# A change to a kernel

A Trainium2 kernel in raw Bass. Each change is traced through the code before it is run; then its result is given, and at the end why.

## The inputs

From the reference program:

~~~python
kernel_name = 'mk_conv_attn_hybrid_d2_conv_nchw96_f8f633'
~~~

The reference program's inputs, by name, type and shape:

~~~text
x: float32 [8, 96, 64, 64]
L0_conv_ln1_g: float32 [96]
L0_conv_ln1_b: float32 [96]
L0_conv_skip_scale: float32 [96]
L0_conv_ln2_g: float32 [96]
L0_conv_ln2_b: float32 [96]
L0_conv_skip_scale2: float32 [96]
L0_conv_in_proj_w: float32 [384, 96]
L0_conv_conv2d_w: float32 [192, 1, 3, 3]
L0_conv_conv2d_b: float32 [192]
L0_conv_x_proj_w: float32 [4, 38, 192]
L0_conv_dt_projs_w: float32 [4, 192, 6]
L0_conv_dt_projs_b: float32 [4, 192]
L0_conv_A_logs: float32 [768, 16]
L0_conv_Ds: float32 [768]
L0_conv_out_norm_g: float32 [192]
L0_conv_out_norm_b: float32 [192]
L0_conv_out_proj_w: float32 [96, 192]
L0_conv_cab_w1: float32 [32, 96, 3, 3]
L0_conv_cab_b1: float32 [32]
L0_conv_cab_w2: float32 [96, 32, 3, 3]
L0_conv_cab_b2: float32 [96]
L0_conv_ca_w1: float32 [3, 96, 1, 1]
L0_conv_ca_b1: float32 [3]
L0_conv_ca_w2: float32 [96, 3, 1, 1]
L0_conv_ca_b2: float32 [96]
L1_attn_Wqkv: float32 [96, 288]
L1_attn_bqkv: float32 [288]
L1_attn_Wff: float32 [96, 96]
L1_attn_bff: float32 [96]
L1_ffn_W1: float32 [384, 96]
L1_ffn_b1: float32 [384]
L1_ffn_W2: float32 [96, 384]
L1_ffn_b2: float32 [96]
~~~

## The kernel

This version passes the check below. Parts that the changes do not touch are left out, as marked.

~~~python
import concourse.bass as bass
import numpy as np
from concourse import mybir
from contextlib import ExitStack
F32 = mybir.dt.float32
BF16 = mybir.dt.bfloat16
F16 = mybir.dt.float16
F8 = mybir.dt.float8e5
ALU = mybir.AluOpType
ACT = mybir.ActivationFunctionType
AX_X = mybir.AxisListType.X
NB, C, H, W = 8, 96, 64, 64
L = H * W
DI = 2 * C
DA = 128
DR = DI - DA
NS = 16
RANK = 6
# ... lines 19 to 24 stand in the diff
HID = 4 * C
MT = HID // 128
SQ3 = 3
EPS = 1e-5
CH = 512
NCH = L // CH
RPC = CH // W
SC = 1024
NSC = L // SC
PAD = W + 2
CRR = 16
CRC = CRR * W
CONVR = H // CRR
SLOTS = 2
# ... lines 39 to 51 left out
    at, cols = 0, {}
# ... lines 53 to 63 left out
def phase_columns():
    at, cols = 0, {}
    for name, shape in (("w_in", (512,)), ("w_x3", (NDIR, 3, XR3)), ("cab1", (3, C)), ("cab2", (3, C))):
# ... lines 67 to 69 left out
def setup_columns():
    at, cols = 0, {}
    for name, shape in (("conv_w", (9,)), ("a_log", (6, NS)), ("ds", (2, NDIR)), ("dt_w", (8, 128)), ("sel", (2, NS)), ("w1_t", (HID,)), ("w2_t", (MT, C))):
# ... lines 73 to 75 left out
def build(nc, x, weights, phase_weights, setup_weights, out, gate_dram, gn_dram):
    bc_dram = nc.dram_tensor("bc", (NDIR, 2, NS, L), F32, kind="Internal").ap()
# ... lines 78 to 82 left out
    def put(name, shape, dt):
        size = int(np.prod(shape[1:])) * (4 if dt == F32 else 2 if dt in (BF16, F16) else 1)
        t = nc.alloc_sbuf_tensor_at(name, shape, dt, offset=place[0])
        place[0] += (size + 31) // 32 * 32
        return t
    wt = put("wt", [128, n_cols], F32)
    conv_diag = put("conv_diag", [128, 9, 128], F32)
    sel = put("sel", [XR3, NS, 2 * 128], BF16)
    dt_w = put("dt_w", [XR3, 3, 8, 128], BF16)
# ... lines 92 to 94 left out
    w2_q = put("w2_q", [128, MT, C], F8)
    b1_q8 = put("b1_q8", [128, MT], F8)
    b2_q8 = put("b2_q8", [C, 1], F8)
# ... lines 98 to 104 stand in the diff
    KB16 = L * 4
    B0 = 6 * KB16
    PADB = (PAD * PAD * 4 + 31) // 32 * 32
    B1, B2, C0 = B0 + PADB, B0 + 2 * PADB, B0 + 3 * PADB
    def big(name, slot, parts=128):
        return at(name, [parts, L], F32, slot)
    def col(name, p=128, i=None):
        first, shape = cols[name]
        ap = wt[0:p, first:first + int(np.prod(shape))]
# ... lines 114 to 118 left out
    def phase_col(t, name, p=128):
        first, shape = pcols[name]
        first -= post_col if first >= post_col else x3_col if first >= x3_col else 0
        ap = t[0:p, first:first + int(np.prod(shape))]
# ... lines 123 to 127 left out
    def scol(t, name, p=128):
        first, shape = scols[name]
        ap = t[0:p, first:first + int(np.prod(shape))]
        return ap.rearrange("p (a b) -> p a b", a=shape[0]) if len(shape) == 2 else ap
    x_tok = at("x_tok", [128, GROUPS, C], F32, B2 + 1536)
    x_nat = big("x_nat", C0 + 512, C)
    w_in_sb = at("w_in_sb", [128, x3_col], F32, KB16)
    gn_t = big("gn_t", 2 * KB16, C)
    cen1 = big("cen1", 3 * KB16, C)
    sq1 = big("sq1", 0, C)
    rs1 = big("rs1", 5 * KB16, C)
    pad = [at(f"pad{i}", [128, PAD, PAD], F32, o) for i, o in enumerate((B0, B1))]
# ... lines 140 to 154 stand in the diff
    scan_place = iter(range(B0, B0 + 64 * KB4, KB4))
    def scan_buf(name, ring=None):
        first = [next(scan_place) for _ in range(ring or 1)][0]
        return at(name, [128, SC] if ring is None else [128, ring, SC], F32, first)
# ... lines 159 to 161 left out
    yrc = big("yrc", 0, DR)
    sqa = big("sqa", KB16)
    sqr = big("sqr", 2 * KB16, DR)
    rs = big("rs", 3 * KB16)
    gate_a2 = big("gate_a2", B0)
    gate_r2 = big("gate_r2", B1, DR)
    gn_2 = big("gn_2", B2, C)
    x1 = big("x1", KB16, C)
    cen2 = big("cen2", 2 * KB16, C)
    sq2 = big("sq2", 3 * KB16, C)
    rs2 = big("rs2", 0, C)
    cpad = at("cpad", [C, H + 2, W], F32, B0)
    hs = at("hs", [C, H + 2, W], F32, B1)
    cb = big("cb", 2 * KB16, C)
    side = big("side", 3 * KB16, C)
    x_nat2 = big("x_nat2", B2, C)
    small = at("small", [128, 128], F32, C0)
    post_w = at("post_w", [128, n_pcols - post_col], F32, C0 + 512)
    x2 = x1
    cen3 = big("cen3", 3 * KB16, C)
    sq3 = big("sq3", 0, C)
    rs3 = big("rs3", 5 * KB16, C)
    tn = big("tn", 4 * KB16, C + 1)
    kv = at("kv", [128, GROUPS, 2 * C], F32, B0)
    kv_m = at("kv_m", [C, C], F32, B2)
    m_sb = at("m_sb", [C, C], F32, B2 + 512)
    f_sb = at("f_sb", [C + 1, C], F32, B2 + 1024)
    x3 = big("x3", 2 * KB16, C)
    KB1 = CH * 2
    h16 = at("h16", [128, 2, MT, CH], F16, B0)
    h16b = at("h16b", [128, 2, MT, CH], F16, B0 + 6 * KB1)
    h8 = at("h8", [128, 2, MT, CH], F8, B0 + 12 * KB1)
    y16 = at("y16", [C, 2, CH], F16, B0 + 15 * KB1)
    y16b = at("y16b", [C, 2, CH], F16, B0 + 17 * KB1)
    q1 = at("q1", [C, 2, CH], F8, B0 + 19 * KB1)
    setup = at("setup", [128, n_scols], F32, 0)
    dt_r = at("dt_r", [XR3, 8, 128], F32, KB16)
    w_x3_sb = at("w_x3_sb", [128, post_col - x3_col], F32, 2 * KB16)
    with ExitStack() as ctx:
        ps2 = [ctx.enter_context(nc.psum_tensor(f"ps{i}", [128, SC], F32)) for i in range(4)]
        ps = [[t[:, s * CH:(s + 1) * CH] for s in range(SLOTS)] for t in ps2]
# ... lines 203 to 205 left out
        xi_mm xi_out xr_mm xr_out za_mm za_out zr_mm zr_out gn_stored gates_ready gates_stored
        conv_mm u_ready conv_r ur_ready xp_mm xp_hi xp_out xp_rest xp_mid xp_low
        parts_zero bc_stored parts_in
# ... lines 209 to 219 left out
        S = {n: ctx.enter_context(nc.semaphore(n)) for n in names}
# ... lines 221 to 228 left out
        with nc.Block() as block:
# ... lines 230 to 241 left out
            def _(dve):
# ... lines 243 to 246 left out
                for half in range(2):
                    nc.vector.tensor_copy(sel[:, :, half * 128:half * 128 + 128],
                                          scol(setup, "sel", XR3)[:, half, :].unsqueeze(2).broadcast_to([XR3, NS, 128]))
                src = scol(setup, "dt_w", XR3)
                nc.vector.tensor_copy(dt_w[:, 0, :, :], src).then_inc(S["setup_dve"], 1)
                dve.wait_ge(S["setup_dve"], 1)
                nc.vector.tensor_tensor(dt_r[:, :, :], src, dt_w[:, 0, :, :], ALU.subtract).then_inc(S["setup_dve"], 1)
                dve.wait_ge(S["setup_dve"], 2)
                nc.vector.tensor_copy(dt_w[:, 1, :, :], dt_r[:, :, :]).then_inc(S["setup_dve"], 1)
                dve.wait_ge(S["setup_dve"], 3)
                nc.vector.tensor_tensor(dt_w[:, 2, :, :], dt_r[:, :, :], dt_w[:, 1, :, :], ALU.subtract)
# ... lines 258 to 265 left out
                dve.wait_ge(S["setup_act"], 1)
                nc.vector.tensor_scalar(a_neg[:, :, :], a_neg[:, :, :], -1.0, None, ALU.mult)
                dve.wait_ge(S["setup_pool"], 1)
# ... lines 269 to 280 stand in the diff
        def ln_exp_tables(act):
            act.add_instruction(mybir.InstLoadActFuncSet(name=nc.get_next_instruction_name(),
                                                         act_func_set_id=LN_EXP_SET, ins=[], outs=[]))
        def sl(j):
            return slice(j * CH, (j + 1) * CH) if isinstance(j, int) else bass.ds(j * CH, CH)
        def rows(j, by=0):
            return slice(j * RPC + by, j * RPC + by + RPC) if isinstance(j, int) else bass.ds(j * RPC + by, RPC)
        def rc(ap):
            return ap.rearrange("p (r w) -> p r w", w=W)
        def staggered(*stages):
            for t in range(NCH + max(lag for lag, _ in stages)):
                for lag, stage in sorted(stages, key=lambda s: -s[0]):
                    if 0 <= t - lag < NCH:
                        stage(t - lag)
        def wait_free(eng, freed, j, slots=1):
            if j >= slots:
                eng.wait_ge(freed, j - slots + 1)
        def ln_sum(pe, j, src, ready, bank, freed, done):
            pe.wait_ge(ready, j + 1)
            wait_free(pe, freed, j)
            pe.matmul(bank[0:C, :], col("ones_c", C), src[0:C, sl(j)], start=True, stop=True).then_inc(done, 1)
        def ln_center(dve, j, src, bank, mean_mm, cen, centered):
            dve.wait_ge(mean_mm, j + 1)
            dve.tensor_tensor(cen[:, sl(j)], src[0:C, sl(j)], bank[0:C, :], ALU.subtract).then_inc(centered, 1)
# ... lines 305 to 307 left out
        def ln_root(act, j, bank, var_mm, root, logged, done, p=C):
# ... lines 309 to 315 left out
        def prep_a(img):
            bank = dict(zip(("turn0", "turn1", "mean", "za", "var", "zr", "xi", "xr"), sum(ps, [])))
            with nc.Block() as block:
                @block.sync
                def _(sp):
                    sp.dma_start(w_in_sb[:, :], phase_weights[:, 0:x3_col]).then_inc(S["w_in_loaded"], 16)
                    sp.wait_ge(S["gn_ready"], NCH)
                    sp.dma_start(gn_dram, gn_t[:, :]).then_inc(S["gn_stored"], 16)
# ... lines 324 to 328 left out
                def _(act):
# ... lines 330 to 340 left out
                    def z_out(j):
                        act.wait_ge(S["za_mm"], j + 1)
                        act.copy(gate_a[:, sl(j)], bank["za"]).then_inc(S["za_out"], 1)
                        act.wait_ge(S["zr_mm"], j + 1)
                        act.copy(gate_r[:, sl(j)], bank["zr"][0:DR, :]).then_inc(S["zr_out"], 1)
# ... lines 346 to 350 left out
                def _(dve):
                    for j in range(NCH):
                        dve.bn_stats(rs1[:, 8 * j:8 * j + 6], x_nat[:, sl(j)]).then_inc(S["gn_stats"], 1)
                    dve.wait_ge(S["gn_stats"], NCH)
# ... lines 355 to 357 left out
                    dve.tensor_tensor(rs1[:, 66:67], rs1[:, 64:65], bank["xi"][0:C, 0:1], ALU.subtract)\
# ... lines 359 to 392 left out
                def _(pe):
# ... lines 394 to 403 left out
                    def turn(j):
                        wait_free(pe, S["gn_scaled"], j, 2)
                        for q in range(4):
                            mm = pe.transpose(bank[f"turn{j % 2}"][0:C, q * 128:(q + 1) * 128], x_tok[:, 4 * j + q, :],
                                              col("ident"))
                        mm.then_inc(S["x_turned"], 1)
                    def in_proj(j):
                        pe.wait_ge(S["ln1_ready"], j + 1)
                        for name, lo, hi_ in (("xi", 0, 128), ("xr", 128, 256), ("za", 256, 384), ("zr", 384, 512)):
                            wait_free(pe, S[name + "_out"], j)
                            pe.matmul(bank[name], w_in[:, lo:hi_], cen1[:, sl(j)], start=True, stop=True)\
                              .then_inc(S[name + "_mm"], 1)
                    staggered((0, turn),
                              (1, lambda j: ln_sum(pe, j, gn_t, S["gn_ready"], bank["mean"], S["ln1_centered"],
                                                   S["ln1_mean_mm"])),
# ... lines 419 to 433 stand in the diff
                    sp.wait_ge(S["gates_ready"], NCH)
# ... lines 435 to 447 stand in the diff
                    for k in (1, 3):
                        pool.memset(parts[0:6 * NS, k, :], 0.0).then_inc(S["parts_zero"], 1)
                @block.tensor
                def _(pe):
                    with pe.Fori(0, NCH // SLOTS) as pair_of:
                        for s in range(SLOTS):
                            j = pair_of * SLOTS + s
                            pe.wait_ge(S["u_ready"], j + 1)
                            for t in range(9):
                                mm = pe.matmul(ps[0][s], conv_diag[:, t, :],
                                               pad[0][:, rows(j, t // 3), t % 3:t % 3 + W],
                                               start=(t == 0), stop=(t == 8))
                            mm.then_inc(S["conv_mm"], 1)
                    pe.wait_ge(S["u_ready"], NCH + SLOTS)
                    pe.wait_ge(S["ur_ready"], CONVR)
                    for i in range(2 * NCH):
                        o, j = divmod(i, NCH)
# ... lines 465 to 478 stand in the diff
                    act.sem_inc(S["u_ready"], SLOTS)
                    with act.Fori(0, NCH // SLOTS) as pair_of:
                        for s in range(SLOTS):
                            j = pair_of * SLOTS + s
# ... lines 483 to 489 left out
                        part = bass.ds(pair_of * CRC, CRC)
                        act.activation(ur[0:DR, part], conv_acc[0:DR, part], ACT.Silu,
                                       bias=col("conv_b", 128, 1)[0:DR, :])
# ... lines 493 to 506 stand in the diff
                        act.copy(mid[o][:, sl(j)], rest[:, i % SLOTS, :]).then_inc(S["xp_mid"], 1)
                    for i in range(2 * NCH + 1):
                        if i < 2 * NCH:
# ... lines 510 to 525 stand in the diff
                        acc = rc(conv_acc[:, bass.ds(j * CRC, CRC)])
                        for t in range(9):
                            tap = pad[1][:, bass.ds(j * CRR + t // 3, CRR), t % 3:t % 3 + W]
                            weight = col("conv_wr")[:, t:t + 1]
# ... lines 530 to 535 left out
                    def remainder(i):
                        o, j = divmod(i, NCH)
                        dve.wait_ge(S["xp_hi"], i + 1)
# ... lines 539 to 550 stand in the diff
                            remainder(i)
                        if i > 0:
                            lowest(i - 1)
        def scan():
            pb, pc, py = ps2[0:2], ps2[2], ps2[3]
            def chunk_at(T, c):
                return c if T < 3 else NSC - 1 - c
            def span(first, n):
                return slice(first, first + n)
            def chunk(t, T, at):
                if T % 3 == 1:
                    return t[:, :].rearrange("p (h w) -> p w h", w=W)[:, span(at * (SC // H), SC // H), :]
# ... lines 563 to 570 stand in the diff
                         ((g + 1) // NSC, (g + 1) % NSC) if g + 1 < 6 * NSC else None)
            def slot(g, n):
                return (g * NS + n) % RING
            def c_landed(T, c, n):
                before = sum(32 if t % 3 == 2 else 16 for t in range(T)) * (NSC * NS // CRING)
                return (c * (NS // CRING) + (n // CRING + 1)) * (32 if T % 3 == 2 else 16) + before
            def b_landed(T, c, i):
                before = sum(32 if t % 3 == 2 else 16 for t in range(T)) * (NSC * NP // BRING)
                return (c * (NP // BRING) + (i // BRING + 1)) * (32 if T % 3 == 2 else 16) + before
            with nc.Block() as block:
                @block.sync
                def _(sp):
                    def spread_row(T, at, kind, n, dst, landed):
                        if T % 3 < 2:
                            sp.dma_start(dst, bc_dram[2 * (T // 3) + kind, T % 3, n:n + 1, span(at * SC, SC)]
                                         .broadcast_to([128, SC])).then_inc(S[landed], 16)
                        else:
                            for h in range(2):
                                sp.dma_start(dst[DR * h:DR * h + DR, :],
                                             bc_dram[2 * (T // 3) + kind, h, n:n + 1, span(at * SC, SC)]
                                             .broadcast_to([DR, SC])).then_inc(S[landed], 16)
# ... lines 592 to 598 stand in the diff
                                spread_b(T, at, g, POOLED.index(n + B_AHEAD))
# ... lines 600 to 605 stand in the diff
                    for i in range(sum(m < B_AHEAD for m in POOLED)):
                        spread_b(0, 0, 0, i)
                    each_chunk(steps)
                @block.tensor
                def _(pe):
# ... lines 611 to 628 stand in the diff
                        if n == 0:
                            pe.wait_ge(S["y_taken"], g + CREDIT)
                        pe.wait_ge(S["weighted"], g * NS + n + 1 + CREDIT)
                        for q in range(2):
                            mm = pe.matmul(py[:, q * CH:(q + 1) * CH], col("ident"),
                                           state[:, slot(g, n), q * CH:(q + 1) * CH],
                                           start=(n == 0), stop=(n == NS - 1))
                        mm.then_inc(S["summed"], 1)
                    def steps(T, c, previous, following):
                        g = c + T * NSC
                        at = chunk_at(T, c)
                        for n in range(NS):
# ... lines 641 to 645 left out
                            elif previous:
                                add_up(g - 1, NS + n - LAG)
                            if n == PRE_AT and following:
# ... lines 649 to 654 stand in the diff
                    for n in range(NS - LAG, NS):
                        add_up(6 * NSC - 1, n)
                @block.scalar
                def _(act):
                    ln_exp_tables(act)
                    act.sem_inc(S["carried"], CREDIT)
                    def carry_on(T, g, n):
                        last = SC - 1 if T < 3 else 0
                        act.wait_ge(S["scanned"], g * NS + n + 1 + CREDIT)
                        act.copy(carry[:, n:n + 1], state[:, slot(g, n), last:last + 1]).then_inc(S["carried"], 1)
                    def softplus_abs(T, g):
                        bias = col("dt_b", 128, T)
                        act.wait_ge(S["pre_mm"], g + 1)
                        act.activation(zexp[:, :], pc[:, :], ACT.Abs, bias=bias).then_inc(S["dt_abs"], 1)
                    def softplus_relu(T, g):
                        act.activation(relu_v[:, :], pc[:, :], ACT.Relu, bias=col("dt_b", 128, T))\
# ... lines 671 to 674 left out
                    def softplus_one(g):
                        act.wait_ge(S["dt_exp"], g + 1)
                        act.wait_ge(S["dt_relu"], g + 1)
                        act.activation(pc[:, :], zexp[:, :], ACT.Identity, bias=col("one")).then_inc(S["dt_one"], 1)
                    def softplus_ln(g):
                        act.activation(log_z[:, :], zexp[:, :], ACT.Ln, bias=col("one")).then_inc(S["dt_ln"], 1)
                    def delta_out(g):
                        act.wait_ge(S["du_ready"], g + 1)
                        act.wait_ge(S["decayed"], g * NS)
                        act.copy(delta[:, :], pc[:, :]).then_inc(S["delta_ready"], 1)
                    def steps(T, c, previous, following):
                        g = c + T * NSC
                        for n in range(NS):
# ... lines 688 to 696 left out
                            if following:
                                if n == PRE_AT + 1:
                                    softplus_abs(following[0], g + 1)
                                if n == PRE_AT + 2:
                                    softplus_relu(following[0], g + 1)
# ... lines 702 to 714 left out
                    act.copy(delta[:, :], pc[:, :]).then_inc(S["delta_ready"], 1)
                    each_chunk(steps)
                    carry_on(5, 6 * NSC - 1, NS - 1)
                @block.vector
                def _(dve):
                    for q in ("scanned", "y_taken"):
                        dve.sem_inc(S[q], CREDIT)
                    def u_of(T, at):
                        return chunk(ur if T % 3 == 2 else ua, T, at)
                    def softplus_low(g):
                        dve.wait_ge(S["dt_one"], g + 1)
                        dve.scalar_tensor_tensor(pc[:, :], pc[:, :], 1.0, zexp[:, :], ALU.subtract, ALU.subtract)\
                           .then_inc(S["dt_low"], 1)
                    def softplus_high(g):
                        dve.wait_ge(S["dt_low"], g + 1)
                        dve.tensor_tensor(pc[:, :], relu_v[:, :], pc[:, :], ALU.subtract).then_inc(S["dt_high"], 1)
                    def softplus_sum(g):
                        dve.wait_ge(S["dt_high"], g + 1)
                        dve.wait_ge(S["dt_ln"], g + 1)
                        dve.tensor_tensor(pc[:, :], log_z[:, :], pc[:, :], ALU.add).then_inc(S["delta_sum"], 1)
                    def next_du(T, at, g):
                        dve.wait_ge(S["delta_sum"], g + 1)
                        dve.wait_ge(S["dbu_pooled"], g * NP + CREDIT)
# ... lines 738 to 743 stand in the diff
                            d = d_sum[:, 0:1] if T == 0 else d_sum[:, 1:2]
                            dve.scalar_tensor_tensor(y, u_of(T, at), d, py[:, :], ALU.mult, ALU.add)\
                               .then_inc(S["y_taken"], 1)
                        else:
                            dve.tensor_tensor(y, y, like(py[:, :], T), ALU.add).then_inc(S["y_taken"], 1)
                    def steps(T, c, previous, following):
                        g = c + T * NSC
                        before = (previous[0], chunk_at(*previous)) if previous else None
                        after = (following[0], chunk_at(*following)) if following else None
                        way = slice(None, None, 1 if T < 3 else -1)
# ... lines 754 to 789 left out
                    dve.tensor_tensor(du[:, :], pc[:, :], u_of(0, 0), ALU.mult).then_inc(S["du_ready"], 1)
                    each_chunk(steps)
                    take_y(5, 0, 6 * NSC - 1)
                @block.gpsimd
                def _(pool):
                    pool.sem_inc(S["weighted"], CREDIT)
                    pool.sem_inc(S["dbu_pooled"], CREDIT)
                    def times_b(T, c, i):
                        g = c + T * NSC
# ... lines 799 to 804 left out
                    def steps(T, c, previous, following):
                        g = c + T * NSC
# ... lines 807 to 814 left out
        def post_a(img):
            bank = dict(zip(("yr", "on_mean", "on_var", "out", "ln2_mean", "ln2_var", "cab1_0", "cab1_1"),
                            sum(ps, [])))
            with nc.Block() as block:
                @block.sync
                def _(sp):
# ... lines 821 to 824 left out
                    sp.wait_ge(S["x1_ready"], NCH)
                    sp.dma_start(x_nat2[:, :], img(xv)).then_inc(S["x_back"], 16)
                @block.tensor
                def _(pe):
                    first = cols["ident"][0] + DR
                    hi_ = wt[:, first:first + 128]
# ... lines 831 to 835 left out
                    def sum_192(j, a, r, name, ready, freed, done):
# ... lines 837 to 839 left out
                        pe.matmul(bank[name], col("ones_di", DR), r[:, sl(j)],
                                  start=False, stop=True).then_inc(done, 1)
                    def out_proj(j):
# ... lines 843 to 845 left out
                        pe.matmul(bank["out"][0:C, :], col("w_out", DR)[:, 1, :], yrc[:, sl(j)],
# ... lines 847 to 859 left out
                    def cab1(j):
                        pe.wait_ge(S["ln2_ready"], min(j + 2, NCH))
                        wait_free(pe, S["sides_out"], j, 2)
                        for t in range(3):
                            mm = pe.matmul(bank[f"cab1_{j % 2}"][0:C, :], phase_col(post_w, "cab1", C)[:, t, :],
                                           cpad[:, rows(j, t), :], start=(t == 0), stop=(t == 2))
                        mm.then_inc(S["cab1_mm"], 1)
# ... lines 867 to 872 left out
                    def cab2(j):
                        pe.wait_ge(S["gelu_out"], min(j + 2, NCH))
                        wait_free(pe, S["cb_out"], j, 2)
                        for t in range(3):
                            mm = pe.matmul(ps[0][j % 2][0:C, :], phase_col(post_w, "cab2", C)[:, t, :],
                                           hs[:, rows(j, t), :], start=(t == 0), stop=(t == 2))
                        mm.then_inc(S["cab2_mm"], 1)
                    staggered((0, cab1), (1, cab1_sum), (3, cab2))
                    pe.wait_ge(S["pooled"], NCH + 1)
# ... lines 882 to 887 left out
                def _(act):
                    ln_exp_tables(act)
                    def yr_copy(j):
                        act.wait_ge(S["yr_mm"], j + 1)
                        act.copy(yrc[:, sl(j)], bank["yr"][0:DR, :]).then_inc(S["yr_copied"], 1)
# ... lines 893 to 896 left out
                    def on_affine(j):
# ... lines 898 to 900 left out
                        act.activation(yrc[:, sl(j)], yrc[:, sl(j)], ACT.Identity, bias=col("on", DR)[:, 1, 1:2],
                                       scale=col("on", DR)[:, 1, 0:1]).then_inc(S["on_affine"], 1)
# ... lines 903 to 915 left out
                    def gelu(j):
                        act.wait_ge(S["side_mm"], j + 1)
                        for i in range(3):
                            dst, src = (slice(1, W), slice(0, W - 1)) if i == 0 else \
                                (slice(0, W), slice(0, W)) if i == 1 else (slice(0, W - 1), slice(1, W))
                            last = act.activation(hs[32 * i:32 * i + 32, rows(j, 1), dst],
                                                  rc(ps[2][j % 2][32 * i:32 * i + 32, :])[:, :, src],
# ... lines 923 to 930 left out
                    act.activation(small[0:SQ3, 17:18], ps[1][0][0:SQ3, 0:1], ACT.Relu, bias=col("ca1_b", SQ3),
                                   scale=1.0 / L).then_inc(S["ca1_out"], 1)
# ... lines 933 to 936 left out
                def _(pool):
                    pool.wait_ge(S["gated"], NCH)
# ... lines 939 to 942 left out
                def _(dve):
# ... lines 944 to 972 left out
                    dve.wait_ge(S["ln2_var_mm"], NCH)
# ... lines 974 to 976 left out
                    def sides(j):
                        dve.wait_ge(S["cab1_mm"], j + 1)
                        for i in range(3):
                            dst, src = (slice(1, W), slice(0, W - 1)) if i == 0 else \
# ... lines 981 to 989 left out
                    dve.wait_ge(S["pooled"], NCH)
                    dve.tensor_reduce(small[0:C, 16:17], small[0:C, 20:20 + NCH], AX_X, ALU.add)\
                       .then_inc(S["pooled"], 1)
        def post_b(img, b):
            bank = dict(zip(("t1_mean", "t1_var", "kv0", "kv1", "kvt", "m", "f"), sum(ps, [])))
            bank.update(zip(("attn", "t2_mean", "t2_var", "y", "h0", "h1", "h2"), sum(ps, [])))
            with nc.Block() as block:
# ... lines 997 to 1007 left out
                def _(pe):
                    def kv_proj(j):
                        pe.wait_ge(S["tn_ready"], j + 1)
                        for i in (2 * j, 2 * j + 1):
                            wait_free(pe, S["kv_copied"], i, 2)
                            for q in range(2):
                                t = 2 * i + q
                                mm = pe.matmul(bank[f"kv{i % 2}"][:, q * 2 * C:(q + 1) * 2 * C],
                                               tn[:, t * 128:(t + 1) * 128], col("w_kv", C + 1),
                                               start=True, stop=True)
                            mm.then_inc(S["kv_mm"], 1)
                    def kv_sum(j):
                        pe.wait_ge(S["kv_copied"], 2 * j + 2)
                        for t in range(4 * j, 4 * j + 4):
                            mm = pe.matmul(bank["kvt"][0:C, 0:C], kv[:, t, C:2 * C], kv[:, t, 0:C],
                                           start=(t == 0), stop=(t == GROUPS - 1))
                        if j == NCH - 1:
                            mm.then_inc(S["kvt_mm"], 1)
# ... lines 1026 to 1048 left out
                    def back(j):
                        pe.wait_ge(S["h_quant"], j + 1)
                        wait_free(pe, S["y_half"], j)
                        for m in range(MT):
                            mm = pe.matmul(bank["y"][0:C, :], w2_q[:, m, :], h8[:, j % 2, m, :],
                                           start=(m == 0), stop=(m == MT - 1))
                        mm.then_inc(S["y_mm"], 1)
# ... lines 1056 to 1062 left out
                def _(act):
# ... lines 1064 to 1075 left out
                    act.copy(m_sb[:, :], bank["m"][0:C, 0:C]).then_inc(S["m_out"], 1)
                    def half(j):
                        if j >= 2:
                            act.wait_ge(S["h_biased"], j - 1)
                        for m in range(MT):
                            act.wait_ge(S["h_mm"], j * MT + m + 1)
                            act.copy(h16[:, j % 2, m, :], bank[f"h{m}"]).then_inc(S["h_half"], 1)
# ... lines 1083 to 1088 left out
                    def y_half(j):
# ... lines 1090 to 1092 left out
                        act.copy(y16[:, j % 2, :], bank["y"][0:C, :]).then_inc(S["y_half"], 1)
# ... lines 1094 to 1101 left out
                def _(dve):
                    def weigh(j):
                        if j == 0:
                            dve.wait_ge(S["ca_ready"], 1)
                            dve.wait_ge(S["x1_skipped"], NCH)
# ... lines 1107 to 1160 left out
def pack(inputs):
# ... lines 1162 to 1168 left out
    def put(name, value, p0=0):
        t, (first, shape) = (wt, cols[name]) if name in cols else (wp, pcols[name]) if name in pcols else \
            (ws, scols[name])
        value = _np.asarray(value)
        t[p0:p0 + value.shape[0], first:first + int(_np.prod(shape))] = value.reshape(value.shape[0], -1)
# ... lines 1174 to 1190 left out
    for k in range(NDIR):
        half = slice(DR * (k % 2), DR * (k % 2) + DR)
        T, TR = 3 * (k // 2) + k % 2, 3 * (k // 2) + 2
        for p in range(3):
            dt0 = 6 * NS + p * RANK
            to_rows = [(k - k % 2 + i, (k % 2) * 3 * NS + p * NS, RANK + i * NS, NS) for i in range(2)]
# ... lines 1197 to 1245 left out
    row = _np.arange(XR3)
    part = _np.where(row < 6 * NS, row // NS % 3, (row - 6 * NS) // RANK)
# ... lines 1248 to 1271 left out
~~~

## The check

Each version is built for the chip and then run in the instruction-level simulator with its race detector on. The run must end, and the outputs must be finite and agree with the reference within bounds. A version can fail by a data race, a semaphore race, a deadlock, NaN or inf, wrong values, a read of memory that it has not written, or a refusal by the build. The simulator fills memory that was never written with NaN and refuses most reads of bytes that still belong to an earlier tile. The race detector takes semaphore waits and drains, with what follows from them, as order. Queue order serves between TensorE's matmuls and transposes, except in the row-tile case below; on another engine it does not order a compute instruction's write after an earlier compute instruction's read, whatever the distance. It also counts as data races, when nothing orders them, two engines on one PSUM bank and 32-partition quadrant, reads included; two matmuls from different row tiles of one tiling mode into one bank and quadrant; and two Pool instructions in which different Q7 cores both read or both write the same 16 partitions, the cores being counted from each operand's start partition. A wait on an engine's compute instruction covers its earlier compute instructions. Most reads of SBUF or PSUM bytes last written under another tensor's name are refused, padding included.

## Change 1, to the kernel above

~~~diff
--- before.py
+++ after.py
@@ -19,6 +19,8 @@
 XR3 = 3 * (RANK + 2 * NS)
 NDIR = 4
 DT0, C_ROW, XROWS = 2 * NS, 4 * NS, 6 * NS
+PIECE = DT0 + 2 * RANK
+LATE = 16
 GROUPS = 32
 HEADS = 6
 HD = C // HEADS
@@ -98,7 +100,7 @@
     b1_q = put("b1_q", [128, MT], F32)
     b2_q = put("b2_q", [C, 1], F32)
     carry = put("carry", [128, NS], F32)
-    w_xp = put("w_xp", [128, 3, XROWS], F32)
+    w_xp = put("w_xp", [128, 4, 128], F32)
     base = place[0]
     def at(name, shape, dt, offset):
         return nc.alloc_sbuf_tensor_at(name, shape, dt, offset=base + offset)
@@ -140,15 +142,17 @@
     gate_a = big("gate_a", B2)
     gate_r = big("gate_r", 4 * KB16, DR)
     gn_small = at("gn_small", [C, 64], F32, C0)
-    rest = at("rest", [DT0 + 2 * RANK, SLOTS, CH], F32, C0 + 512)
+    rest = at("rest", [PIECE, SLOTS, CH], F32, C0 + 512)
     ua = big("ua", 0)
     ur = big("ur", KB16)
     parts = at("parts", [XR3, NDIR, L], BF16, 2 * KB16)
     conv_acc = big("conv_acc", 5 * KB16)
-    xf = [big(f"xf{i}", o, XROWS) for i, o in enumerate((5 * KB16, B0))]
-    hi, mid, lo = ([at(f"{n}{i}", [DT0 + 2 * RANK, L], BF16, o) for i, o in enumerate(where)]
-                   for n, where in (("hi", (4 * KB16, B1 + KB16 // 2)), ("mid", (4 * KB16 + KB16 // 2, B2)),
-                                    ("lo", (B1, B2 + KB16 // 2))))
+    HALF = KB16 // 2
+    xf_nat = big("xf_nat", B0, XROWS)
+    xf_col = [at(f"xf_col{i}", [XROWS, L // 2], F32, o) for i, o in enumerate((C0 + 512 + 12288, 5 * KB16 + HALF))]
+    hi, mid, low = ([at(f"{n}{i}", [PIECE, L], BF16, o) for i, o in enumerate(where)]
+                    for n, where in (("hi", (B1, 4 * KB16)), ("mid", (B1 + HALF, 4 * KB16 + HALF)),
+                                     ("low", (C0 + 512 + 4096, 5 * KB16))))
     ya = big("ya", 4 * KB16)
     yr = big("yr", 5 * KB16)
     KB4 = SC * 4
@@ -269,12 +273,13 @@
                 w3 = phase_col(w_x3_sb, "w_x3")
                 for g in range(2):
                     for order in range(2):
-                        for i, lo_p, hi_p in ((order, 0, 128), (2, DR * order, DR * order + DR)):
+                        for i, src, lo_p, hi_p in ((order, order, 0, 128),
+                                                   (2 + order, 2, DR * order, DR * order + DR)):
                             for to, st, first, count in ((NS * g, 2 * g, 3 * NS * order, NS),
                                                          (C_ROW + NS * g, 2 * g + 1, 3 * NS * order, NS),
                                                          (DT0 + RANK * g, 2 * g + order, 6 * NS, RANK)):
                                 nc.vector.tensor_copy(w_xp[lo_p:hi_p, i, to:to + count],
-                                                      w3[lo_p:hi_p, st, i, first:first + count])
+                                                      w3[lo_p:hi_p, st, src, first:first + count])
             @block.gpsimd
             def _(pool):
                 pool.memset(w_xp[:, :, :], 0.0).then_inc(S["setup_pool"], 1)
@@ -419,15 +424,20 @@
                               (2, lambda j: ln_sum(pe, j, sq1, S["ln1_squared"], bank["var"], S["ln1_log"],
                                                    S["ln1_var_mm"])),
                               (4, in_proj))
+        def to_parts(eng, o, p, g, piece):
+            return eng.dma_start(parts[(3 * o + p) * NS:(3 * o + p + 1) * NS, 2 * g, :],
+                                 piece[o][NS * g:NS * g + NS, :])
+        def to_parts_dt(eng, o, p, g, piece):
+            return eng.dma_start(parts[6 * NS + p * RANK:6 * NS + (p + 1) * RANK, 2 * g + o, :],
+                                 piece[o][DT0 + RANK * g:DT0 + RANK * g + RANK, :])
+        def to_rows(eng, o, part, g, kind):
+            row = NS * g if kind == 0 else C_ROW + NS * g
+            if o == 0:
+                return eng.dma_start(bc_dram[2 * g + kind, 0], xf_nat[row:row + NS, :])
+            return eng.dma_start(bc_dram[2 * g + kind, 1, :, part * (L // 2):(part + 1) * (L // 2)],
+                                 xf_col[part][row:row + NS, :])
         def prep_b():
             xp_bank = [ps[2 + i // SLOTS][i % SLOTS] for i in range(2 * SLOTS)]
-            def stack(eng, o, p, piece, made):
-                eng.wait_ge(made, (o + 1) * NCH)
-                for g in range(2):
-                    eng.dma_start(parts[(3 * o + p) * NS:(3 * o + p + 1) * NS, 2 * g, :],
-                                  piece[o][NS * g:NS * g + NS, :]).then_inc(S["parts_in"], 16)
-                    eng.dma_start(parts[6 * NS + p * RANK:6 * NS + (p + 1) * RANK, 2 * g + o, :],
-                                  piece[o][DT0 + RANK * g:DT0 + RANK * g + RANK, :]).then_inc(S["parts_in"], 16)
             with nc.Block() as block:
                 @block.sync
                 def _(sp):
@@ -435,13 +445,29 @@
                     sp.dma_start(gate_dram[0:DA, :], gate_a[:, :]).then_inc(S["gates_stored"], 16)
                     sp.dma_start(gate_dram[DA:DI, :], gate_r[:, :]).then_inc(S["gates_stored"], 16)
                     sp.wait_ge(S["parts_zero"], 2)
-                    for o in range(2):
-                        stack(sp, o, 0, hi, S["xp_rest"])
-                        stack(sp, o, 2, lo, S["xp_low"])
+                    sp.wait_ge(S["xp_hi"], NCH)
+                    for g in range(2):
+                        to_parts(sp, 0, 0, g, hi).then_inc(S["parts_in"], 16)
+                        to_parts_dt(sp, 0, 0, g, hi).then_inc(S["parts_in"], 16)
+                    sp.wait_ge(S["xp_out"], NCH)
+                    for g in range(2):
+                        for kind in range(2):
+                            to_rows(sp, 0, 0, g, kind).then_inc(S["bc_stored"], 16)
+                    sp.wait_ge(S["xp_mid"], NCH)
+                    for g in range(2):
+                        to_parts(sp, 0, 1, g, mid).then_inc(S["parts_in"], 16)
+                        to_parts_dt(sp, 0, 1, g, mid).then_inc(S["parts_in"], 16)
+                    sp.wait_ge(S["xp_low"], NCH)
+                    for g in range(2):
+                        to_parts(sp, 0, 2, g, low).then_inc(S["parts_in"], 16)
+                        to_parts_dt(sp, 0, 2, g, low).then_inc(S["parts_in"], 16)
+                    sp.wait_ge(S["xp_out"], NCH + NCH // 2)
+                    for g in range(2):
+                        for kind in range(2):
+                            to_rows(sp, 1, 0, g, kind).then_inc(S["bc_stored"], 16)
                     sp.wait_ge(S["gates_stored"], 32)
-                    sp.wait_ge(S["gn_stored"], 16)
                     sp.wait_ge(S["bc_stored"], 8 * 16)
-                    sp.wait_ge(S["parts_in"], 24 * 16)
+                    sp.wait_ge(S["parts_in"], 12 * 16)
                 @block.gpsimd
                 def _(pool):
                     pool.wait_ge(S["gn_stored"], 16)
@@ -465,14 +491,13 @@
                         if i >= 2 * SLOTS:
                             pe.wait_ge(S["xp_rest"], i - 2 * SLOTS + 1)
                             pe.wait_ge(S["xp_out"], i - 2 * SLOTS + 1)
-                        out_ = xp_bank[i % (2 * SLOTS)][0:XROWS, :]
+                        out_ = xp_bank[i % (2 * SLOTS)]
                         if o == 0:
                             pe.matmul(out_, w_xp[:, 0, :], ua[:, sl(j)], start=True, stop=False)
                         else:
                             by_col = ua[:, :].rearrange("p (h w) -> p w h", w=W)[:, rows(j), :]
                             pe.matmul(rc(out_), w_xp[:, 1, :], by_col, start=True, stop=False)
-                        half = slice(DR * o, DR * o + DR)
-                        pe.matmul(out_, w_xp[half, 2, :], ur[half, sl(j)], start=False, stop=True)\
+                        pe.matmul(out_, w_xp[:, 2 + o, :], ur[:, sl(j)], start=False, stop=True)\
                           .then_inc(S["xp_mm"], 1)
                 @block.scalar
                 def _(act):
@@ -493,14 +518,14 @@
                         turned = ur[DR:128, :].rearrange("p (w h) -> p h w", h=H)[:, bass.ds(pair_of * CRR, CRR), :]
                         act.activation(turned, rc(conv_acc[DR:128, part]), ACT.Silu,
                                        bias=col("conv_b", 128, 1)[DR:128, :]).then_inc(S["ur_ready"], 1)
-                    act.wait_ge(S["gates_stored"], 32)
-                    act.wait_ge(S["gn_stored"], 16)
                     def take(i):
                         o, j = divmod(i, NCH)
+                        if i == NCH:
+                            act.wait_ge(S["gates_stored"], 32)
                         act.wait_ge(S["xp_mm"], i + 1)
-                        act.copy(hi[o][:, sl(j)], xp_bank[i % (2 * SLOTS)][0:DT0 + 2 * RANK, :])\
-                           .then_inc(S["xp_hi"], 1)
-                        act.copy(xf[o][:, sl(j)], xp_bank[i % (2 * SLOTS)][0:XROWS, :]).then_inc(S["xp_out"], 1)
+                        act.copy(hi[o][:, sl(j)], xp_bank[i % (2 * SLOTS)][0:PIECE, :]).then_inc(S["xp_hi"], 1)
+                        xf = xf_nat[:, sl(j)] if o == 0 else xf_col[j // 4][:, sl(j % 4)]
+                        act.copy(xf, xp_bank[i % (2 * SLOTS)][0:XROWS, :]).then_inc(S["xp_out"], 1)
                     def middle(i):
                         o, j = divmod(i, NCH)
                         act.wait_ge(S["xp_rest"], i + 1)
@@ -510,16 +535,6 @@
                             take(i)
                         if i > 0:
                             middle(i - 1)
-                        if i in (NCH, 2 * NCH):
-                            o = i // NCH - 1
-                            act.wait_ge(S["xp_out"], (o + 1) * NCH)
-                            for g in range(2):
-                                for kind, row in ((0, NS * g), (1, C_ROW + NS * g)):
-                                    act.dma_start(bc_dram[2 * g + kind, o], xf[o][row:row + NS, :])\
-                                       .then_inc(S["bc_stored"], 16)
-                            if o == 0:
-                                act.wait_ge(S["parts_zero"], 2)
-                            stack(act, o, 1, mid, S["xp_mid"])
                 @block.vector
                 def _(dve):
                     with dve.Fori(0, CONVR) as j:
@@ -539,12 +554,12 @@
                         dve.wait_ge(S["xp_out"], i + 1)
                         if i >= SLOTS:
                             dve.wait_ge(S["xp_low"], i - SLOTS + 1)
-                        dve.tensor_tensor(rest[:, i % SLOTS, :], xp_bank[i % (2 * SLOTS)][0:DT0 + 2 * RANK, :],
+                        dve.tensor_tensor(rest[:, i % SLOTS, :], xp_bank[i % (2 * SLOTS)][0:PIECE, :],
                                           hi[o][:, sl(j)], ALU.subtract).then_inc(S["xp_rest"], 1)
                     def lowest(i):
                         o, j = divmod(i, NCH)
                         dve.wait_ge(S["xp_mid"], i + 1)
-                        dve.tensor_tensor(lo[o][:, sl(j)], rest[:, i % SLOTS, :], mid[o][:, sl(j)], ALU.subtract)\
+                        dve.tensor_tensor(low[o][:, sl(j)], rest[:, i % SLOTS, :], mid[o][:, sl(j)], ALU.subtract)\
                            .then_inc(S["xp_low"], 1)
                     for i in range(2 * NCH + 1):
                         if i < 2 * NCH:
@@ -563,8 +578,8 @@
                 return t[:, span(at * SC, SC)]
             def like(t, T):
                 return t.rearrange("p (w h) -> p w h", h=H) if T % 3 == 1 else t
-            def part_cols(at, k, q):
-                return parts[:, k, span(at * SC + q * CH, CH)]
+            def part_cols(at, k, q, own=slice(0, XR3)):
+                return parts[own, k, span(at * SC + q * CH, CH)]
             def each_chunk(body):
                 for g in range(6 * NSC):
                     body(g // NSC, g % NSC, ((g - 1) // NSC, (g - 1) % NSC) if g > 0 else None,
@@ -592,7 +607,12 @@
                     def steps(T, c, previous, following):
                         g = c + T * NSC
                         at = chunk_at(T, c)
+                        if T == 0 and following[0] == 1:
+                            sp.wait_ge(S["bc_stored"], 12 * 16)
                         for n in range(NS):
+                            if g * NS + n < LATE // 2:
+                                late(2 * n)
+                                late(2 * n + 1)
                             sp.wait_ge(S["weighted"], g * NS + n - CRING + 1 + CREDIT)
                             spread_row(T, at, 1, n, c_sb[:, n % CRING, :], f"c_in_{n % CRING}")
                             if n + B_AHEAD in POOLED:
@@ -600,6 +620,13 @@
                             if n + B_AHEAD - NS in POOLED and following:
                                 spread_b(following[0], chunk_at(*following), g + 1,
                                          POOLED.index(n + B_AHEAD - NS))
+                    def late(i):
+                        if i < 4:
+                            to_rows(sp, 1, 1, i // 2, i % 2).then_inc(S["bc_stored"], 16)
+                        else:
+                            p = (i - 4) // 4
+                            which = to_parts if i % 2 == 0 else to_parts_dt
+                            which(sp, 1, p, i // 2 % 2, (hi, mid, low)[p]).then_inc(S["parts_in"], 16)
                     def spread_b(T, at, g, i):
                         sp.wait_ge(S["dbu_pooled"], g * NP + i - BRING + 1 + CREDIT)
                         spread_row(T, at, 0, POOLED[i], b_sb[:, i % BRING, :], f"b_in_{i % BRING}")
@@ -611,18 +638,20 @@
                     pe.sem_inc(S["summed"], CREDIT)
                     def spread(T, at, bank, n):
                         first = (0, 128, 64)[T % 3]
+                        own = slice(0, 3 * NS) if T == 0 else slice(0, XR3)
                         for q in range(2):
-                            mm = pe.matmul(bank[:, q * CH:(q + 1) * CH], sel[:, n, first:first + 128],
-                                           part_cols(at, 2 * (T // 3), q), start=True, stop=True)
+                            mm = pe.matmul(bank[:, q * CH:(q + 1) * CH], sel[own, n, first:first + 128],
+                                           part_cols(at, 2 * (T // 3), q, own), start=True, stop=True)
                         return mm
                     def pre_dt(T, at):
                         ways = [(2 * (T // 3) + T % 3,) * 2] if T % 3 < 2 else \
                             [(2 * (T // 3) + h, 4 + 2 * (T // 3) + h) for h in range(2)]
+                        own = slice(6 * NS, XR3) if T == 0 else slice(0, XR3)
                         for q in range(2):
                             for i, (k, w) in enumerate(ways):
                                 for p in range(3):
-                                    mm = pe.matmul(pc[:, q * CH:(q + 1) * CH], dt_w[:, p, w, :],
-                                                   part_cols(at, k, q), start=(i == 0 and p == 0),
+                                    mm = pe.matmul(pc[:, q * CH:(q + 1) * CH], dt_w[own, p, w, :],
+                                                   part_cols(at, k, q, own), start=(i == 0 and p == 0),
                                                    stop=(i == len(ways) - 1 and p == 2))
                         mm.then_inc(S["pre_mm"], 1)
                     def add_up(g, n):
@@ -649,6 +678,8 @@
                                 next_at = chunk_at(*following)
                                 pe.wait_ge(S["delta_ready"], g + 1)
                                 pe.wait_ge(S["du_ready"], g + 1)
+                                if g == NSC - 1:
+                                    pe.wait_ge(S["parts_in"], 24 * 16)
                                 pre_dt(following[0], next_at)
                     pre_dt(0, 0)
                     each_chunk(steps)
@@ -738,6 +769,9 @@
                         dve.tensor_tensor(like(du[:, :], T), like(pc[:, :], T), u_of(T, at), ALU.mult)\
                            .then_inc(S["du_ready"], 1)
                     def take_y(T, at, g):
+                        if g == 0:
+                            dve.wait_ge(S["parts_in"], 24 * 16)
+                            dve.wait_ge(S["bc_stored"], 12 * 16)
                         y = chunk(yr if T % 3 == 2 else ya, T, at)
                         dve.wait_ge(S["summed"], g * NS + NS + CREDIT)
                         if T in (0, 2):
~~~

### Trace

1. The hunks in order.
 - Constants `PIECE` = 32+12 = 44 and `LATE` = 16 are added.
 - `w_xp` grows from [128,3,96] to [128,4,128].
 - `xf`, `hi`, `mid` and `lo` get new places; `lo` becomes `low`; `xf_nat` and `xf_col` replace `xf`.
 - The setup copies give the remainder weights their own slots 2 and 3.
 - `to_parts` and `to_parts_dt` replace `stack`, and `to_rows` replaces ACT's `bc_dram` DMAs; SP now issues every such DMA.
 - In prep_b the counts drop to 8 (`bc_stored`) and 12 (`parts_in`) DMAs, and SP's `gn_stored` wait goes.
 - xp matmuls use all 128 columns and K=128. ACT's gate wait moves to `i == NCH`, and its `gn_stored` wait goes.
 - In scan, SP issues `late` DMAs, T=0 matmuls read partition slices, and PE, DVE and SP get new waits.

2. Layout. KB16 = 16384, B0 = 98304, PADB = 17440, B1 = 115744, B2 = 133184, C0 = 150624. `hi0` is B1..+8192 and `mid0` is +8192..+16384, inside pad1. `hi1` and `mid1` fill 65536..81920, which is gate_r and later `ya`. `low1` is 81920..90112 and `xf_col1` 90112..98304, which is conv_acc and later `yr`. `rest` ends at C0+4608, where `low0` begins (155232..163424); `xf_col0` is 163424..171616. No two live prep_b buffers overlap. The space total cannot be formed, since `n_cols` and the scan rings are left out; `w_xp` adds 2048-1152 = 896 bytes.

3. Weights. `pool.memset(w_xp[:, :, :], 0.0)` covers the wider tensor, and DVE waits `setup_pool` before copying. Slot 2 has only rows 0..63 filled, slot 3 only rows 64..127. Does the K=128 matmul on `ur[:, sl(j)]` mix the halves? The foreign half meets zero weights. All of `ur` is written before `pe.wait_ge(S["ur_ready"], CONVR)` passes, so there is no NaN times zero. Columns 96..127 yield zeros in the bank, unread. Output of 128 partitions × 512 fp32 is one bank, which is legal.

4. ACT writing over old buffers in prep_b. `take(0)` writes `hi0` over pad1, which DVE's convolution read, and `xf_nat` over pad0, which PE read. The `xp_mm` wait follows PE's `ur_ready` wait, ACT's Silu and, through the unprinted part of that loop, the convolution results. PE's own conv reads precede `xp_mm` on its queue. `xf_col[1]` is written by ACT at i=12..15 over conv_acc, which ACT itself read earlier. Queue order on ACT does not settle that, but `ur_ready` → PE → `xp_mm` → ACT does. `low1`, written by DVE, follows `xp_mid`, which ACT raises after that chain.

5. Gates. With the wait moved to i=8, do takes 0..7 touch gate_a (B2) or gate_r (4·KB16)? They write B1 and B0 areas only. `hi1` starts at i=8, exactly where `act.wait_ge(S["gates_stored"], 32)` stands. SP issued those DMAs before anything dependent on i=8, so no cycle forms.

6. Removed `gn_stored` waits. `parts` lies over gn_t and cen1. Pool waits `gn_stored` 16, then zeros, and SP waits `parts_zero` 2 before any parts DMA. The order reaches SP through Pool. ACT's new targets avoid gn_t.

7. SP's prep_b sequence. `xp_hi` ≥ 8 means the `hi0` copies of takes 0..7 are done, so 4 DMAs of `hi0` go; `xp_out` ≥ 8 gives 4 rows DMAs; `xp_mid` ≥ 8 and `xp_low` ≥ 8 give 4 each. `xp_out` ≥ 12 means o=1, j=0..3, which is all of `xf_col[0]`; 4 more rows DMAs. `parts_in` totals 12 and `bc_stored` 8, equal to the final waits of 192 and 128. Each wait needs the full count, so the shared semaphores carry no ambiguity. The ACT/DVE pipeline does not wait on those DMAs, hence no deadlock.

8. Bank reuse. PE at i=4 waits `xp_rest` 1 and `xp_out` 1, both for i=0. DVE's `remainder` still waits `xp_out` before reading the bank, so ACT and DVE never read one bank together.

9. Late DMAs. In chunk g=0, n=0..7 issue late(0)..late(15). i=0..3: g=0,0,1,1 and kind=0,1,0,1 on part 1. i=4..7 is p=0 with g=0,0,1,1, alternating `to_parts` and `to_parts_dt`; i=8..11 is p=1 and i=12..15 p=2. Totals reach 12·16 and 24·16. Sources are `hi1`, `mid1`, `low1` and `xf_col1`, last written by ACT or DVE in prep_b, and SP no longer waits `xp_low` 16. Does the block end order them? The printed scan has PE reading `parts` at `pre_dt(0, 0)` without any wait of its own, relying on SP's end-of-block `parts_in` wait, so the block boundary joins the engines. Whether it also drains them is not printed; the Pool memset over cen1 at prep_b's start, which waits only `gn_stored`, leans on the same boundary.

10. Do scan writes hit the sources of late DMAs? Scan buffers begin at B0 = 98304, above 98304's lower neighbour `xf_col1`. `ya` (hi1, mid1) is first written by `take_y` at g=0, behind `dve.wait_ge(S["parts_in"], 24 * 16)` and `bc_stored` 12·16. `yr` follows at T=2 on the same DVE, after those waits. `hi0`, `mid0`, `low0`, `xf_nat` and `xf_col0`, which the scan buffers may overlay, were drained by SP's prep_b waits.

11. T=0 reads of `parts` beside late writes. Late writes rows 48..95 of k=0,2 and rows 96..113 of k=1,3. T=0 spread reads rows 0..47 of k=0; T=0 `pre_dt` reads rows 96..113 of k=0, filled by `to_parts_dt` with o=0. These are disjoint. Values: half 0 of `sel` serves T%3=0 and the 64-offset slice mixes halves for T=2, so half 0 should select only the order-0 rows; the sel packing is not printed.

12. Row tiles. `pre_dt` for T=0 has K=18 at partition 96, a legal 32-row position; spread has K=48 at partition 0, a 64-row tile. They write pc and pb, different banks. All T=0 matmuls into one bank share one row tile; T=1 uses full height, another mode. `py` stays K=128. No row-tile conflict results.

13. T=1 reads. The first T=1 `pre_dt` is in g=3 and waits `parts_in` 24·16. Spread's calls are unprinted; T=1 spreads running before that point would need a lookahead of most of a chunk. SP reads `bc_dram[..., 1]` only for T≥1, and the B prefetch reaches one chunk ahead; its wait of 12·16 stands at the start of chunk 3 of T=0, before `spread_b(following...)`.

14. Deadlock in scan: SP reaches n=7 of chunk 0 needing only earlier `weighted` and `dbu_pooled` counts. DVE first blocks in `take_y` for g=0, which needs chunk 0's sums anyway. PE blocks at g=3. No cycle appears.

15. Weighing: every reused region traced above has a closing wait or leans on the block boundary. The riskiest access is `late` reading `hi1`/`mid1` beneath `ya`, closed by DVE's two waits in `take_y` at g==0. The remaining doubt is unprinted lookahead, the block boundary and the space total. The forecast is a pass.

Verdict before the run: it passes the check (chance of passing: 82 in 100).

### Result

The version passed the check. It also gave the right result on a Trainium2 chip.

## Why change 1 passed

A near version read memory that it had not written, or went out of bounds:

~~~text
RuntimeError: Attempt to read data for sbuf tensor parts_78 (id: 35) accessed memory that's potentially conflicting with
  - gn_t_66 (line 106, 
~~~

From that version to this one:

~~~diff
--- before.py
+++ after.py
@@ -579,6 +579,6 @@
             def like(t, T):
                 return t.rearrange("p (w h) -> p w h", h=H) if T % 3 == 1 else t
-            def part_cols(at, k, q):
-                return parts[:, k, span(at * SC + q * CH, CH)]
+            def part_cols(at, k, q, own=slice(0, XR3)):
+                return parts[own, k, span(at * SC + q * CH, CH)]
             def each_chunk(body):
                 for g in range(6 * NSC):
@@ -639,16 +639,18 @@
                     def spread(T, at, bank, n):
                         first = (0, 128, 64)[T % 3]
+                        own = slice(0, 3 * NS) if T == 0 else slice(0, XR3)
                         for q in range(2):
-                            mm = pe.matmul(bank[:, q * CH:(q + 1) * CH], sel[:, n, first:first + 128],
-                                           part_cols(at, 2 * (T // 3), q), start=True, stop=True)
+                            mm = pe.matmul(bank[:, q * CH:(q + 1) * CH], sel[own, n, first:first + 128],
+                                           part_cols(at, 2 * (T // 3), q, own), start=True, stop=True)
                         return mm
                     def pre_dt(T, at):
                         ways = [(2 * (T // 3) + T % 3,) * 2] if T % 3 < 2 else \
                             [(2 * (T // 3) + h, 4 + 2 * (T // 3) + h) for h in range(2)]
+                        own = slice(6 * NS, XR3) if T == 0 else slice(0, XR3)
                         for q in range(2):
                             for i, (k, w) in enumerate(ways):
                                 for p in range(3):
-                                    mm = pe.matmul(pc[:, q * CH:(q + 1) * CH], dt_w[:, p, w, :],
-                                                   part_cols(at, k, q), start=(i == 0 and p == 0),
+                                    mm = pe.matmul(pc[:, q * CH:(q + 1) * CH], dt_w[own, p, w, :],
+                                                   part_cols(at, k, q, own), start=(i == 0 and p == 0),
                                                    stop=(i == len(ways) - 1 and p == 2))
                         mm.then_inc(S["pre_mm"], 1)
~~~

The fragile place is the T=0 reads of `parts`. That buffer, `at("parts", [XR3, NDIR, L], BF16, 2 * KB16)`, lies over `gn_t` and `cen1`; its k=0 plane falls in `gn_t`. Before the scan, prep_b fills k=0 only at rows 0..47 (`to_parts`, o=0) and 96..113 (`to_parts_dt`, o=0). Pool's memset covers k=1 and 3 only. Rows 48..95 of k=0 arrive through `late`, which SP issues inside the scan.

The passing version reads just what is there: `own = slice(0, 3 * NS) if T == 0` gives rows 0..47 in `spread`, and `own = slice(6 * NS, XR3) if T == 0` gives 96..113 in `pre_dt`. Full-height reads start with T=1, behind `pe.wait_ge(S["parts_in"], 24 * 16)` at `g == NSC - 1`.

The near version read `parts[:, k, ...]`, all 114 rows, including rows 48..95, which still held `gn_t` bytes. The message, cut off as printed, names `parts` against `gn_t`. The refused instruction is not named; likely it is `pre_dt(0, 0)`, the first printed read. The deciding rule is the check's: most reads of bytes last written under another tensor's name are refused. Zero weights would not excuse the read. What the near version does on a chip is not run.

The trace in hindsight. The forecast was right. Step 11 decided it: late rows 48..95 of k=0 against T=0 reads of 0..47 and 96..113, with `to_parts_dt` named as writer of the latter. It did not name the writer of rows 0..47 nor say that rows 48..95 still hold `gn_t`, and step 15 ranked `late` under `ya` as riskiest instead. Step 1 has one false count: prep_b's `bc_stored` count does not drop to 8. It was 8 DMAs before the change and stays 8, while `late` brings the total to 12; only `parts_in` drops, from 24 to 12. The forecast does not rest on it. Steps 9, 11 and 13 rested on what is not printed: whether the block boundary drains, the `sel` packing and the `spread` calls. The pass settles, for the simulator, that the space total, boundary and lookahead hold; the chip run separately gave the right result.

To carry over. When part of a buffer's fill is deferred past its first reader, list the rows written by then and compare them with the full operand slice of each early matmul, rows meant to be cancelled by zero weights included.
